# A change to a kernel

A Trainium2 kernel in raw Bass. Each change is traced through the code before it is run; then its result is given, and at the end why.

## The inputs

From the reference program:

~~~python
kernel_name = 'mk_flamingo_gated_d2_seqx_r4_66d0e7'
~~~

The reference program's inputs, by name, type and shape:

~~~text
x: float32 [16, 128, 1024]
ctx_4096: float32 [16, 128, 1024]
mask_1x1xSxS2_bk0: bool [1, 1, 128, 128]
g_xattn: float32 [2]
g_ffn: float32 [2]
L0_xattn_Wq: float32 [512, 128]
L0_xattn_Wk: float32 [512, 128]
L0_xattn_Wv: float32 [512, 128]
L0_xattn_Wo: float32 [128, 512]
L0_xattn_bo: float32 [128]
L0_xattn_g: float32 [1, 128, 1]
L0_ffn_Wb: float32 [1024, 1024]
L0_ffn_bias: float32 [1024]
L0_ffn_Wr: float32 [8, 1024]
L0_ffn_A: float32 [8, 16, 1024]
L0_ffn_Bm: float32 [8, 1024, 16]
L1_xattn_Wq: float32 [1024, 4096]
L1_xattn_Wk: float32 [1024, 1024]
L1_xattn_Wv: float32 [1024, 1024]
L1_xattn_Wo: float32 [4096, 1024]
L1_ffn_weight: float32 [1024, 1024]
L1_ffn_bias: float32 [1024]
L1_ffn_gate_w: float32 [8, 1024]
L1_ffn_in_channel_scale: float32 [8, 1024]
L1_ffn_out_channel_scale: float32 [8, 1024]
~~~

## The kernel

This version passes the check below. Parts that the changes do not touch are left out, as marked.

~~~python
from contextlib import ExitStack
import math
import numpy as np
import concourse.bass as bass
from concourse import mybir
F32 = mybir.dt.float32
F32R = mybir.dt.float32r
U8 = mybir.dt.uint8
U32 = mybir.dt.uint32
ALU = mybir.AluOpType
ACT = mybir.ActivationFunctionType
AX = mybir.AxisListType
P = 128
BANK = 512
FIRST = 1
BATCH, SEQ, DM = 16, 128, 1024
# ... lines 17 to 19 left out
class Arena:
    def __init__(self, nc, prefix, at):
        self.nc, self.prefix, self.at, self.begins = nc, prefix, at, {}
    def __call__(self, name, shape, dt=F32, over=None):
        at = self.at if over is None else self.begins[over]
        self.begins[name] = at
        if over is None:
# ... lines 27 to 34 stand in the diff
    NB = BANK // SEQ
    NGRP = BATCH // NB
    VW = 4
    VC = VW * HD
# ... lines 39 to 44 stand in the diff
        sems.append(nc.alloc_semaphore(name="c_" + name))
        return sems[-1]
# ... lines 47 to 51 left out
    wk = {"lo": sb("wk_lo", [P, KT, HD], F32R), "hi": sb("wk_hi", [P, KT, HD], F32R),
          "raw": sb("wk_raw", [P, KT, HD], over="wk_lo")}
    wv = {"lo": sb("wv_lo", [P, KT, VC], F32R), "hi": sb("wv_hi", [P, KT, VC], F32R),
# ... lines 55 to 61 stand in the diff
    mf, empty, sees = sb("mf", [P, SEQ]), sb("empty", [P, SEQ]), sb("sees", [P, SEQ])
# ... lines 63 to 65 left out
    cx_land = [sem(f"cx_land{i}") for i in range(BATCH)]
# ... lines 67 to 70 left out
    wv_lo_dve, wv_lo_pool = sem("wv_lo_dve"), sem("wv_lo_pool")
# ... lines 72 to 83 stand in the diff
        return j * NGRP + g + 1
    def half(j):
        return j * PER_J // BATCH
    def batch(j, i):
        return (j * PER_J + i) % BATCH
    def bank(u):
        return p_u[(u - 1) % NPS]
    def after(engine, done, count):
        if count > 0:
            engine.wait_ge(done, count)
# ... lines 94 to 99 left out
    sp, pool, act, dve, pe = nc.sync, nc.gpsimd, nc.scalar, nc.vector, nc.tensor
    def load_cx(b):
        sp.dma_start(tokens(b)(cx["raw"]), ctxT[b]).then_inc(cx_land[b], 16)
    def load_wv(q):
        if q > 0:
            sp.wait_ge(made, made_v(q * NKV // 2 - 1, PER_J - 1))
        src = Wv.rearrange("(k p) (q n) -> q p k n", p=P, n=VC)[q]
        for i in range(PIECES):
            sp.dma_start(piece(i)(wv["raw"]), piece(i)(src)).then_inc(wv_land[i], 16)
    def load_wk(j):
        if j > 0:
            sp.wait_ge(made, made_k(j - 1, NGRP - 1))
        sp.dma_start(wk["raw"][:, :, :], Wk.rearrange("(k p) (j n) -> j p k n", p=P, n=HD)[j])\
            .then_inc(wk_land, 16)
    def store_k(j, g):
        n = k_count(j, g)
        sp.wait_ge(k_lo, n)
        sp.dma_start(k_out[g * NKV + j], k_sb[n % 2][:, :, :].bitcast(F32)).then_inc(k_store[n % 2], 16)
    def store_v(j, i):
        n, b = v_count(j, i), batch(j, i)
        first = (b // NB) * NKV + VW * half(j)
        cols = slice((b % NB) * HD, (b % NB + 1) * HD)
# ... lines 122 to 129 stand in the diff
    def cx_round(b):
        act.wait_ge(cx_land[b], 16)
        round_hi(cx, tokens(b)).then_inc(cx_hi, 1)
# ... lines 133 to 136 left out
    def wk_round(j):
        act.wait_ge(wk_land, 16 * (j + 1))
        round_hi(wk, lambda t: t[:, :, :]).then_inc(wk_hi, 1)
# ... lines 140 to 147 stand in the diff
        A(k_sb[n % 2][:, 0, :], k_raw[n % 2][:, 1, :], ACT.Copy).then_inc(k_hi, 1)
    V = nc.vector
    def cx_low_dve(b):
        dve.wait_ge(cx_hi, b + 1)
        low(V, cx, tokens(b)).then_inc(cx_lo_dve, 1)
    def wk_low(j):
        dve.wait_ge(wk_hi, j + 1)
        low(V, wk, lambda t: t[:, :, :]).then_inc(wk_lo, 1)
    def wv_low_dve(q):
        for i in range(1, PIECES, 2):
            dve.wait_ge(wv_hi, PIECES * q + i + 1)
# ... lines 159 to 165 stand in the diff
        n, u = k_count(j, g), made_k(j, g)
        src, mid, r = bank(u), P // 2, rot
        def w(t, lo_, hi_):
            return t[lo_:hi_, :].rearrange("p (o t) -> p o t", o=1).to_broadcast([hi_ - lo_, NB, SEQ])
        def by_batch(t):
            return t.rearrange("p (b t) -> p b t", b=NB)
        dve.wait_ge(made, u)
        if n == 1:
            dve.wait_ge(table_in, 48)
        after(dve, k_store[n % 2], 16 * ((n - 1) // 2))
        V.tensor_tensor(by_batch(k_raw[n % 2][:, 1, :]), by_batch(src[:, :]), w(cos, 0, P), ALU.mult)
        after(dve, rot_done, n - 1)
        V.tensor_tensor(by_batch(r[mid:P, :]), by_batch(src[0:mid, :]), w(sin, 0, mid), ALU.mult)
        V.tensor_tensor(by_batch(r[0:mid, :]), by_batch(src[mid:P, :]), w(sin, mid, P), ALU.mult)\
            .then_inc(emptied, 1)
    G = nc.gpsimd
# ... lines 182 to 188 left out
    def finish_k(j, g):
        n = k_count(j, g)
        t = k_raw[n % 2][:, 1, :]
        pool.wait_ge(emptied, made_k(j, g))
        G.tensor_tensor(t, t, rot[:, :], ALU.add).then_inc(rot_done, 1)
        pool.wait_ge(k_hi, n)
        G.tensor_tensor(k_sb[n % 2][:, 1, :], t, k_sb[n % 2][:, 0, :].bitcast(F32), ALU.subtract)\
            .then_inc(k_lo, 1)
# ... lines 197 to 202 left out
    def value(j, i):
        u, q, b = made_v(j, i), half(j), batch(j, i)
        after(pe, emptied, u - NPS)
        if q == 0:
            cx_ready(b)
        for k in range(KT):
            m, rest = divmod(k, KT // PIECES)
            if b == 0 and rest == 0:
                pe.wait_ge(wv_lo_dve if m % 2 else wv_lo_pool, PIECES // 2 * q + m // 2 + 1)
            for t, (x, w) in enumerate(SPLIT):
                mm = M(bank(u)[:, :], tokens(b)(cx[x])[:, k, :], wv[w][:, k, :],
                       start=(k == 0 and t == 0), stop=(k == KT - 1 and t == 2))
        mm.then_inc(made, 1)
    def key(j, g):
        u = made_k(j, g)
        after(pe, emptied, u - NPS)
        if g == 0:
            pe.wait_ge(wk_lo, j + 1)
        if j == 0:
            for b in range(NB * g, NB * g + NB):
                cx_ready(b)
        for k in range(KT):
            for t, (w, x) in enumerate(SPLIT):
                mm = M(bank(u)[:, :], wk[w][:, k, :], cx[x][g][:, k, :],
                       start=(k == 0 and t == 0), stop=(k == KT - 1 and t == 2))
        mm.then_inc(made, 1)
    def drained(engine, g):
        engine.wait_ge(emptied, made_k(NKV - 1, g))
    def run(early):
        def gpsimd():
            wv_low(0)
            for b in range(8, BATCH):
# ... lines 235 to 239 left out
                            base=0, pattern=[[-1, P]], channel_multiplier=1).then_inc(const_pool, 1)
# ... lines 241 to 252 stand in the diff
            for b in range(1, 4):
                load_cx(b)
            load_wk(0)
            for dst, src in ((cos, cos_t), (sin, sin_t), (m8, mask)):
                sp.dma_start(dst[:, :], src).then_inc(table_in, 16)
# ... lines 258 to 277 stand in the diff
            for b in range(1, 4):
# ... lines 279 to 296 stand in the diff
                dve.wait_ge(table_in, 48)
                V.tensor_copy(mf[:, :], m8[:, :].bitcast(U8)).then_inc(const_dve, 1)
            def mask_turned():
                dve.wait_ge(const_pe, 1)
                V.tensor_copy(keep[:, :], p_m[:, 0:SEQ]).then_inc(const_dve, 1)
            def mask_tables():
# ... lines 303 to 306 left out
                V.tensor_tensor(keep[:, :], keep[:, :], empty[:, :], ALU.add).then_inc(const_dve, 1)
                V.tensor_tensor(cos_q[:, :], cos[:, :], sees[:, :], ALU.mult).then_inc(const_dve, 1)
                V.tensor_tensor(sin_q[:, :], sin[:, :], sees[:, :], ALU.mult).then_inc(const_dve, 1)
            cx_low_dve(0)
            wv_low_dve(0)
# ... lines 312 to 332 stand in the diff
                if j == 1:
# ... lines 334 to 336 left out
# ... lines 337 to 346 stand in the diff
# ... lines 347 to 352 left out
    sems = []
    sb = Arena(nc, "a_", FLOOR)
    def sem(name):
        sems.append(nc.alloc_semaphore(name="a_" + name))
        return sems[-1]
# ... lines 358 to 375 left out
    wq, wk, wb, cc, xn, xT = (part[n] for n in ("wq", "wk", "wb", "cc", "xn", "xT"))
# ... lines 377 to 398 left out
    x_sb = [sb("x0", [P, DM]), x1_, x2_, x3]
# ... lines 400 to 421 left out
    x_store = [sem(f"x_store{i}") for i in range(4)]
    c_land, ct_land, n_store = sem("c_land"), sem("ct_land"), sem("n_store")
    n_hi, n_lo = sem("n_hi"), sem("n_lo")
    vo_in, wqk_in, const_in = sem("vo_in"), sem("wqk_in"), sem("const_in")
    wb_in = [sem(f"wb_in{i}") for i in range(2)]
    made, gates, avo_made, avo_out = sem("made"), sem("gates"), sem("avo_made"), sem("avo_out")
# ... lines 428 to 437 left out
    for u, unit in enumerate(in_turn):
        bank_of[unit] = p_tr[u % 2]
        if u >= 2:
            kind, b, r = in_turn[u - 2]
            bank_free[unit] = (kept[kind], b * UNITS_OF[kind] + r + 1)
    def exists(b):
        return 0 <= b < BATCH
    def after(engine, done, count):
        if count > 0:
            engine.wait_ge(done, count)
# ... lines 448 to 458 left out
    def quad(i):
# ... lines 460 to 466 stand in the diff
    def load_c(b, early=False):
# ... lines 468 to 470 left out
    def load_ct(b, early=False):
# ... lines 472 to 474 left out
    def store_x(b):
        if exists(b):
            sp.wait_ge(x2_done, b + 1)
            sp.dma_start(x_out[b], x_sb[b % 4][:, :]).then_inc(x_store[b % 4], 16)
    def store_n(b):
        if exists(b):
            sp.wait_ge(n_lo, b + 1)
# ... lines 482 to 488 stand in the diff
# ... lines 489 to 492 left out
    def load_wqk():
# ... lines 494 to 505 left out
    def rstd_x(b, early=False):
# ... lines 507 to 514 left out
    def c_lo(b, early=False):
# ... lines 516 to 518 left out
    def xn_lo(b, early=False):
# ... lines 520 to 571 left out
    A = nc.scalar.activation
# ... lines 573 to 642 left out
    def xn_hi(b, early=False):
# ... lines 644 to 647 left out
    def c_hi(b, early=False):
# ... lines 649 to 676 left out
    def moments_x(b, early=False):
# ... lines 678 to 680 left out
    def aggregate_x(b, early=False):
        if exists(b) and (b > 0 or early):
            aggregate("x", b)
    def normal_x(b, early=False):
# ... lines 685 to 921 left out
    def lora_up(b):
        if exists(b):
            pe.wait_ge(kept["t"], b + 1)
# ... lines 925 to 932 stand in the diff
    def first_pool():
        constants()
        rstd_x(0, early=True)
    def first_low():
        wqk_low()
        xn_lo(0, early=True)
# ... lines 939 to 948 stand in the diff
            nonlocal g
            def step(s):
                nonlocal g
                if s == 2:
                    pool.wait_ge(front_over, 4)
                    nc.clear_and_free_semaphores(spent)
                    g = next_stage()
                    pool.sem_inc(cleared, 1)
                if s == 1:
# ... lines 958 to 960 left out
                    nc.gpsimd.tensor_scalar(tgx[:, :], tgx[:, :], gn[:, 0:1], math.sqrt(SEQ), ALU.mult, ALU.mult)\
                        .then_inc(made, 1)
                    nc.gpsimd.tensor_scalar(bo_row[:, :], bo_row[:, :], 1.0 / H, None, ALU.mult).then_inc(made, 1)
                    pool.wait_ge(made, 7)
# ... lines 965 to 967 left out
# ... lines 968 to 997 stand in the diff
                if s == BATCH:
# ... lines 999 to 1002 left out
# ... lines 1003 to 1008 stand in the diff
            sp.dma_start(ar[:, :, 0:ER], AT).then_inc(const_in, 16)
            sp.dma_start(ar[:, :, ER:ER + NE], WrT).then_inc(const_in, 16)
            for k in range(KT):
# ... lines 1012 to 1017 stand in the diff
                    sp.wait_ge(qproj, KT * BATCH)
                    sp.wait_ge(turned["q"], KT * BATCH)
                    sp.wait_ge(out_done, 2 * BATCH)
# ... lines 1021 to 1029 stand in the diff
                if s == 0:
                    act.wait_ge(avo_made, 1)
                    A(avo[:, :, :], blocks(p_k[:, :], H), ACT.Copy).then_inc(avo_out, 1)
                if s == 1:
                    act.wait_ge(const_in, 16 * 9)
# ... lines 1035 to 1041 left out
                q_exp(s, 2)
# ... lines 1043 to 1066 stand in the diff
                q_keep(s, 1)
                k_exp(s, 0)
                xn_hi(s + 1)
# ... lines 1070 to 1086 stand in the diff
                k_keep(s, 0)
# ... lines 1088 to 1099 left out
        def vector():
            dve.sem_inc(front_over, 1)
            def step(s):
# ... lines 1103 to 1155 left out
                if s == BATCH:
                    dve.wait_ge(cleared, 1)
                    g.early["dve"][0]()
            steps(step)
        def tensor():
            front_drained(pe, 1)
            pe.wait_ge(vo_in, 32)
            for h in range(H):
                mm = M(p_k[:, h * P:(h + 1) * P], ke[0:DH, 0, h * P:(h + 1) * P], ke[0:DH, 1, h * P:(h + 1) * P],
                       start=True, stop=True)
            mm.then_inc(avo_made, 1)
            front_drained(pe, 3)
            pe.sem_inc(front_over, 1)
            pe.wait_ge(made, 4)
            def step(s):
                base(s - 2, 4)
# ... lines 1172 to 1231 left out
                n_turn(s - 2, 1)
# ... lines 1233 to 1239 stand in the diff
    NB = BANK // SEQ
    NGRP = BATCH // NB
# ... lines 1242 to 1246 left out
    sb = Arena(nc, "g_", FLOOR)
    def sem(name):
        return nc.alloc_semaphore(name="g_" + name)
# ... lines 1250 to 1252 left out
    wq, xn = split("wq", [P, KT, G * HD]), split("xn", [P, KT, BANK])
    k_sb = sb("k", [P, 2, BANK], F32R)
    q = split("q", [P, G, BANK])
    v_sb = sb("v", [P, 2, BANK], F32R)
# ... lines 1257 to 1260 left out
    wo, at = split("wo", [P, G, DM]), split("at", [P, G, BANK])
    res, tg = sb("res", [P, NB, DM]), sb("tg", [P, 1])
    k = {"hi": k_sb[:, 0, :], "lo": k_sb[:, 1, :]}
    v = {"hi": v_sb[:, 0, :], "lo": v_sb[:, 1, :]}
    wo_last = {t: wq[t][:, :, :].rearrange("p (h a) n -> p h (a n)", h=G) for t in ("raw", "hi", "lo")}
# ... lines 1266 to 1268 left out
    const_in, const_pool, const_act = sem("const_in"), sem("const_pool"), sem("const_act")
    land = {n: [sem(f"{n}_land{i}") for i in range(HALVES)] for n in ("xn", "wq", "wo")}
    k_land, v_land = sem("k_land"), sem("v_land")
    wq_hi, wo_hi = (sem(n + "_hi") for n in ("wq", "wo"))
    wo_lo, wo_lo_dve, wq_lo = sem("wo_lo"), sem("wo_lo_dve"), sem("wq_lo")
# ... lines 1274 to 1281 left out
    layer_over, cleared = sem("layer_over"), sem("cleared")
    Wq_v = Wq.rearrange("(k p) (j n) -> j p k n", p=P, j=NKV)
    Wo_v = Wo.rearrange("(j g p) n -> j p g n", p=P, j=NKV)
    class Step:
        def __init__(self, g, j, first=False, group_start=False, group_end=False, last=False):
            self.g, self.j, self.n = g, j, g * NKV + j
            self.first, self.last = first, last
            self.group_start = group_start and not first
            self.group_end = group_end and not last
            self.j_next = 0 if group_end else j + 1
            self.res_group = g - 1 if self.group_start else g
    def steps(engine, body):
        def group(g, first=False, last=False):
# ... lines 1295 to 1298 left out
        group(0, first=True)
# ... lines 1300 to 1302 left out
    def one(view, i):
        return view[bass.ds(i, 1)].rearrange("o p k n -> (o p) k n")
# ... lines 1305 to 1319 left out
    sp, pool, act, dve, pe = nc.sync, nc.gpsimd, nc.scalar, nc.vector, nc.tensor
    def load_halves(name, buf, src):
        for i in range(HALVES):
            sp.dma_start(half(name, i)(buf["raw"]), half(name, i)(src)).then_inc(land[name][i], 16)
# ... lines 1324 to 1342 left out
    def body_sp(z):
# ... lines 1344 to 1352 stand in the diff
            for b in range(NB - 1):
                store_res(z, b)
        if z.last:
# ... lines 1356 to 1372 left out
    def wo_split(n, m, buf):
        pool.wait_ge(wo_hi, FIRST + n * 4 + m + 1)
        subtract_hi(nc.gpsimd, buf, part("wo", m // 2, m % 2)).then_inc(wo_lo, 1)
# ... lines 1376 to 1386 left out
    def body_pool(z):
# ... lines 1388 to 1399 left out
        early = not z.last
# ... lines 1401 to 1407 left out
        if early:
# ... lines 1409 to 1422 stand in the diff
                rotated(n + 1, i)
                if i == 0:
                    wo_split(n, 3, wo)
    A = nc.scalar.activation
    def round_hi(buf, view):
        return A(view(buf["hi"]), view(buf["raw"]), ACT.Copy)
    def quarters(name, buf, count, done, which):
        for m in which:
            act.wait_ge(land[name][m // 2], 16 * count)
            round_hi(buf, part(name, m // 2, m % 2)).then_inc(done, 1)
# ... lines 1433 to 1439 left out
    def body_act(z):
# ... lines 1441 to 1458 left out
        early = not z.last
# ... lines 1460 to 1462 left out
        if early:
            quarters("wq", wq, n + 2, wq_hi, (0,))
# ... lines 1465 to 1477 stand in the diff
                rot_round(n + 1, i)
                if i == 0:
                    quarters("wo", wo, n + 1, wo_hi, range(4))
    V = nc.vector
    def wo_split_dve(n, m, buf):
        dve.wait_ge(wo_hi, FIRST + n * 4 + m + 1)
        subtract_hi(V, buf, part("wo", m // 2, m % 2)).then_inc(wo_lo_dve, 1)
    def rotate(n, i):
# ... lines 1486 to 1516 left out
    def body_dve(z):
        n = z.n
        def add(*units):
            if not z.first:
                for u in units:
                    add_output(n - 1, u)
# ... lines 1523 to 1534 left out
        add(2)
        normalise(0)
        add(3, 4)
# ... lines 1538 to 1550 stand in the diff
                if i < 3:
                    wo_split_dve(n, i, wo)
    M, T = nc.tensor.matmul, nc.tensor.transpose
    def projection(bank, w, cols, x, fresh=None, rows=range(KT)):
# ... lines 1555 to 1592 left out
    def output(n, u, w, heads_=range(G)):
        b, half_ = u // 2, u % 2
        if heads_[0] == 0:
            if half_ == 0:
                pe.wait_ge(at_lo, FIRST + n * NB + b + 1)
# ... lines 1598 to 1604 stand in the diff
# ... lines 1605 to 1609 left out
    def attend(n, first=False):
# ... lines 1611 to 1633 left out
        attend(z.n, first=z.first)
        if not z.last:
            project(z.n + 1, z.g + 1 if z.group_end else None)
    def first_head():
# ... lines 1638 to 1642 left out
        projection(p_proj[0], wq, slice(0, HD), xn).then_inc(q_proj, 1)
    def second_head():
        projection(p_proj[1], wq, slice(HD, 2 * HD), xn, rows=range(KT // 2))
    def second_head_rest():
# ... lines 1647 to 1653 stand in the diff
# ... lines 1654 to 1656 left out
            pool.wait_ge(layer_over, 4)
            nc.clear_and_free_semaphores(spent)
            f = next_stage()
            pool.sem_inc(cleared, 1)
            steps(pool, body_pool)
# ... lines 1662 to 1673 stand in the diff
            for b in range(NB):
                sp.wait_ge(y_added, FIRST + (NGRP * NKV - 1) * NU + 2 * b + 2)
                sp.dma_start(x_out[(NGRP - 1) * NB + b], res[:, b, :]).then_inc(res_out[b], 16)
            for b in range(NB):
# ... lines 1678 to 1697 stand in the diff
                f.early["dve"][u]()
                add_output(NGRP * NKV - 1, u)
            f.early["dve"][NU]()
        def tensor():
# ... lines 1702 to 1708 stand in the diff
                output(last, u, wo_last)
                if u == 1:
                    pe.wait_ge(attn_done, FIRST + NGRP * NKV * NB)
                f.early["pe"][u]()
# ... lines 1713 to 1719 stand in the diff
    PAIR = 2 * SEQ
    NP = BATCH // 2
    RING = 10
# ... lines 1723 to 1731 stand in the diff
    eps, half_neg = sb("eps", [P, 1]), sb("half_neg", [P, 1])
    of_hi, of_raw = sb("of_hi", [NS, 1]), sb("of_raw", [NS, 1])
# ... lines 1734 to 1741 left out
    sb = Arena(nc, "f_", FLOOR + 64 * 1024)
# ... lines 1743 to 1745 left out
    for i in range(2):
# ... lines 1747 to 1755 stand in the diff
    w = sb("w", [P, KT, DM], F32R)
    w_raw = sb("w_raw", [P, KT, DM], over="w")
    sc3 = sb("sc3", [NS, 2, DM], F32R)
# ... lines 1759 to 1767 left out
    x_store = [sem(f"x_store{i}") for i in range(RING)]
# ... lines 1769 to 1777 left out
    def after(engine, done, count):
        if count > 0:
            engine.wait_ge(done, count)
# ... lines 1781 to 1784 left out
    sp, pool, act, dve, pe = nc.sync, nc.gpsimd, nc.scalar, nc.vector, nc.tensor
    def load_x(b):
        sp.dma_start(x_sb[b % RING][:, :], x_in[b]).then_inc(x_land[b % RING], 16)
    def first_loads():
        load_x(0)
        load_x(1)
        sp.dma_start(gw[:, :, :], gate_wT).then_inc(gw_in, 16)
# ... lines 1792 to 1800 stand in the diff
        pool.wait_ge(aggregated, b + 1)
        after(pool, xn_done, b - 1)
        G.tensor_tensor(rstd[i][:, :], mv[i][:, 1:2], eps[:, :], ALU.add).then_inc(eps_added, 1)
# ... lines 1804 to 1834 left out
    A = nc.scalar.activation
# ... lines 1836 to 1887 left out
    def norm(b):
        i = b % 2
        x = x_sb[b % RING]
        dve.wait_ge(x_land[b % RING], 16 * (b // RING) + 16)
        after(dve, aggregated, b - 1)
        for h in range(2):
            V.bn_stats(stats[i][:, h, :], x[:, half(h)]).then_inc(moments, 1)
        dve.wait_ge(moments, 2 * b + 2)
        after(dve, eps_added, b - 1)
        after(dve, xn_done, b - 1)
        V.bn_aggr(mv[i][:, :], stats[i][:, :, :]).then_inc(aggregated, 1)
    def norm_apply(b):
        i = b % 2
        dve.wait_ge(aggregated, b + 1)
        dve.wait_ge(rstd_done, b + 1)
        after(dve, turned, 2 * (b - 2) + 2)
        V.tensor_scalar(xn[i][:, :], x_sb[b % RING][:, :], mv[i][:, 0:1], rstd[i][:, 0:1],
                        ALU.subtract, ALU.mult).then_inc(xn_done, 1)
# ... lines 1906 to 1943 left out
    def first_scales():
        dve.wait_ge(scale_hi, 1)
        dve.wait_ge(masks, 4)
        V.tensor_scalar(sc_raw[:, :, :], sc_raw[:, :, :], of_raw[:, 0:1], None, ALU.mult)\
            .then_inc(scale_part, 1)
        dve.wait_ge(scale_part, 1)
        V.scalar_tensor_tensor(out=sc3[:, :, :], in0=sc_hi[:, :, :].bitcast(F32), scalar=of_hi[:, 0:1],
                               in1=sc_raw[:, :, :], op0=ALU.mult, op1=ALU.add).then_inc(scale_done, 1)
# ... lines 1952 to 1957 left out
    def first_maxima():
        route_max(0)
        route_max(1)
# ... lines 1961 to 2027 left out
# ... lines 2028 to 2035 stand in the diff
        for u in range(4):
# ... lines 2037 to 2045 stand in the diff
            for b in range(2, 6):
# ... lines 2047 to 2049 left out
            G.tensor_scalar(tgb[:, :], tgb[:, :], tg[:, 0:1], None, ALU.mult).then_inc(bias_done, 1)
# ... lines 2051 to 2053 left out
            for p in range(NP):
# ... lines 2055 to 2059 left out
                if p + 1 < NP:
# ... lines 2061 to 2069 stand in the diff
                sp.dma_start(x_out[b], x_sb[b % RING][:, :]).then_inc(x_store[b % RING], 16)
                if b >= 1 and b - 1 + RING < BATCH:
                    sp.wait_ge(x_store[b - 1], 16)
# ... lines 2073 to 2075 left out
        def scalar():
# ... lines 2077 to 2082 left out
            for p in range(NP):
# ... lines 2084 to 2097 left out
                if p + 1 < NP:
# ... lines 2099 to 2108 stand in the diff
                route_share(b)
            for b in range(4, 6):
                norm(b)
# ... lines 2112 to 2184 left out
def flamingo_layers(nc, a, out):
    def scratch(name, shape):
        return nc.dram_tensor(name, shape, F32, kind="Internal").ap()
# ... lines 2188 to 2192 left out
    pairs = [stack.enter_context(nc.psum_tensor(f"pair{i}", [P, 2 * BANK], F32)) for i in range(4)]
# ... lines 2194 to 2196 left out
    kv_sems, run_kv, front_drained = key_value_stage(nc, banks, kept_tiles, a["ctxT"], a["L1_Wk"], a["L1_Wv"], a["mask"],
                                                     a["cos"], a["sin"], k_split, v_split)
    first = linear_attention_moe_stage(nc, banks, pairs, a["x"], a["ctx"], a["ctxT"], a["L0_WqT"], a["L0_WkT"],
# ... lines 2200 to 2202 left out
    later = {}
    def make_second():
        later["second"] = gqa_stage(nc, banks, kept_tiles, x2, xnT, k_split, v_split, a["gate_x1"], a["L1_Wq"],
                                    a["L1_Wo"], x3)
        return later["second"]
    def make_third():
# ... lines 2209 to 2211 left out
    keys_values, layer0 = run_kv(first.early), first.run(kv_sems, make_second, front_drained)
    block = stack.enter_context(nc.Block())
    @block.gpsimd
# ... lines 2215 to 2223 stand in the diff
        for stage in (keys_values, layer0, later["attention"], later["ffn"]):
# ... lines 2225 to 2279 left out
~~~

## The check

Each version is built for the chip and then run in the instruction-level simulator with its race detector on. The run must end, and the outputs must be finite and agree with the reference within bounds. A version can fail by a data race, a semaphore race, a deadlock, NaN or inf, wrong values, a read of memory that it has not written, or a refusal by the build. The simulator fills memory that was never written with NaN and refuses most reads of bytes that still belong to an earlier tile. The race detector takes semaphore waits and drains, with what follows from them, as order. Queue order serves between TensorE's matmuls and transposes, except in the row-tile case below; on another engine it does not order a compute instruction's write after an earlier compute instruction's read, whatever the distance. It also counts as data races, when nothing orders them, two engines on one PSUM bank and 32-partition quadrant, reads included; two matmuls from different row tiles of one tiling mode into one bank and quadrant; and two Pool instructions in which different Q7 cores both read or both write the same 16 partitions, the cores being counted from each operand's start partition. A wait on an engine's compute instruction covers its earlier compute instructions. Most reads of SBUF or PSUM bytes last written under another tensor's name are refused, padding included.

## Change 1, to the kernel above

~~~diff
--- before.py
+++ after.py
@@ -27,8 +27,8 @@
             self.at = at + -(-4 * math.prod(shape[1:]) // 32) * 32
         return self.nc.alloc_sbuf_tensor_at(self.prefix + name, shape, dt, offset=at)
 class Stage:
-    def __init__(self, early, run, sems=()):
-        self.early, self.run, self.sems = early, run, sems
+    def __init__(self, early, run, sems=(), over=None):
+        self.early, self.run, self.sems, self.over = early, run, sems, over
 SPLIT = (("hi", "hi"), ("hi", "lo"), ("lo", "hi"))
 def key_value_stage(nc, banks, kept_tiles, ctxT, Wk, Wv, mask, cos_t, sin_t, k_out, v_out):
     HD, NKV = 128, 8
@@ -39,6 +39,7 @@
     PER_J = BATCH * NKV // VW // NKV
     PIECES = 4
     NPS = 4
+    NV = 4
     sb = Arena(nc, "c_", FLOOR)
     sems = []
     def sem(name):
@@ -55,7 +56,7 @@
           "raw": sb("wv_raw", [P, KT, VC], over="wv_lo")}
     k_sb = [sb(f"k{i}", [P, 2, BANK], F32R) for i in range(2)]
     k_raw = [sb(f"k_raw{i}", [P, 2, BANK], over=f"k{i}") for i in range(2)]
-    v_sb = [sb(f"v{i}", [P, 2, VC], F32R) for i in range(2)]
+    v_sb = [sb(f"v{i}", [P, 2, VC], F32R) for i in range(NV)]
     rot = sb("rot", [P, BANK])
     cos, sin = sb("cos", [P, SEQ]), sb("sin", [P, SEQ])
     m8 = sb("m8", [P, SEQ // 4], U32)
@@ -72,12 +73,16 @@
     made, emptied = sem("made"), sem("emptied")
     v_hi, rot_done, k_hi, k_lo = sem("v_hi"), sem("rot_done"), sem("k_hi"), sem("k_lo")
     k_store = [sem(f"k_store{i}") for i in range(2)]
-    v_store = [sem(f"v_store{i}") for i in range(2)]
+    v_store = [sem(f"v_store{i}") for i in range(NV)]
     const_pool, const_dve, const_pe = sem("const_pool"), sem("const_dve"), sem("const_pe")
+    EACH = [("v", i) for i in range(PER_J)] + [("k", g) for g in range(NGRP)]
+    LAST = [("v", 0), ("v", 1), ("k", 0), ("k", 1), ("v", 2), ("v", 3), ("k", 2), ("k", 3)]
+    def units(j):
+        return LAST if j == NKV - 1 else EACH
     def made_v(j, i):
-        return j * (PER_J + NGRP) + i + 1
+        return j * (PER_J + NGRP) + units(j).index(("v", i)) + 1
     def made_k(j, g):
-        return j * (PER_J + NGRP) + PER_J + g + 1
+        return j * (PER_J + NGRP) + units(j).index(("k", g)) + 1
     def v_count(j, i):
         return j * PER_J + i + 1
     def k_count(j, g):
@@ -122,8 +127,8 @@
         sp.wait_ge(emptied, made_v(j, i))
         for m in range(2):
             sp.dma_start(v_out[first:first + VW].rearrange("w p s n -> p w s n")[:, :, m, cols],
-                         v_sb[n % 2][:, m, :].bitcast(F32).rearrange("p (w n) -> p w n", w=VW))\
-                .then_inc(v_store[n % 2], 16)
+                         v_sb[n % NV][:, m, :].bitcast(F32).rearrange("p (w n) -> p w n", w=VW))\
+                .then_inc(v_store[n % NV], 16)
     A = nc.scalar.activation
     def round_hi(buf, view):
         return A(view(buf["hi"]), view(buf["raw"]), ACT.Copy)
@@ -140,8 +145,8 @@
     def v_round(j, i):
         n = v_count(j, i)
         act.wait_ge(made, made_v(j, i))
-        after(act, v_store[n % 2], 32 * ((n - 1) // 2))
-        A(v_sb[n % 2][:, 0, :], bank(made_v(j, i))[:, :], ACT.Copy).then_inc(v_hi, 1)
+        after(act, v_store[n % NV], 32 * ((n - 1) // NV))
+        A(v_sb[n % NV][:, 0, :], bank(made_v(j, i))[:, :], ACT.Copy).then_inc(v_hi, 1)
     def k_round(j, g):
         n = k_count(j, g)
         act.wait_ge(rot_done, n)
@@ -159,7 +164,7 @@
             low(V, wv, piece(i)).then_inc(wv_lo_dve, 1)
     def v_low(j, i):
         dve.wait_ge(v_hi, v_count(j, i))
-        t = v_sb[v_count(j, i) % 2]
+        t = v_sb[v_count(j, i) % NV]
         V.tensor_tensor(t[:, 1, :], bank(made_v(j, i))[:, :], t[:, 0, :].bitcast(F32), ALU.subtract)\
             .then_inc(emptied, 1)
     def rotate(j, g):
@@ -241,12 +246,14 @@
             for j in range(NKV):
                 if j == NKV - 1:
                     early["pool"][0]()
-                for g in range(NGRP):
-                    finish_k(j, g)
-                    if j == NKV - 1 and 1 <= g < 3:
-                        early["pool"][g]()
-                    if g == 0 and j == NKV // 2 - 1:
+                for kind, i in units(j):
+                    if kind == "k":
+                        finish_k(j, i)
+                    if (kind, i) == ("k", 0) and j == NKV // 2 - 1:
                         wv_low(1)
+                    if (kind, i) == ("k", 1) and j == NKV - 1:
+                        early["pool"][1]()
+                        early["pool"][2]()
         def sync():
             load_cx(0)
             load_wv(0)
@@ -258,20 +265,25 @@
             for b in range(4, BATCH):
                 load_cx(b)
             for j in range(NKV):
-                for i in range(PER_J):
-                    store_v(j, i)
-                if j == NKV // 2 - 1:
-                    load_wv(1)
-                for g in range(NGRP):
-                    if j == NKV - 1 and g < 2:
-                        sp.wait_ge(made, made_k(j, g))
-                        early["sync"][g]()
-                    store_k(j, g)
-                if j + 1 < NKV:
-                    load_wk(j + 1)
+                for kind, i in units(j):
+                    if kind == "v":
+                        store_v(j, i)
+                        if i == PER_J - 1 and j == NKV // 2 - 1:
+                            load_wv(1)
+                        if i == PER_J - 1 and j == NKV - 2:
+                            early["sync"][0]()
+                        continue
+                    if i == NGRP - 1 and j + 1 < NKV:
+                        load_wk(j + 1)
+                    if i == 0 and j == NKV - 1:
+                        for g in range(2):
+                            sp.wait_ge(made, made_k(j, g))
+                            early["sync"][g + 1]()
+                    store_k(j, i)
             for i in range(2):
                 sp.wait_ge(k_store[i], 16 * NKV * NGRP // 2)
-                sp.wait_ge(v_store[i], 32 * NKV * PER_J // 2)
+            for i in range(NV):
+                sp.wait_ge(v_store[i], 32 * NKV * PER_J // NV)
         def scalar():
             cx_round(0)
             wv_round(0)
@@ -279,18 +291,22 @@
                 cx_round(b)
             wk_round(0)
             for j in range(NKV):
-                for i in range(PER_J):
-                    v_round(j, i)
-                    if j == 0:
-                        for b in range(3 * i + 4, 3 * i + 7):
-                            cx_round(b)
-                    if j > 0 and i == 0:
-                        wk_round(j)
-                for g in range(NGRP):
-                    k_round(j, g)
-                    if j == NKV - 1 and g < 3:
-                        early["act"][g]()
-                    if g == 0 and j == NKV // 2 - 1:
+                for kind, i in units(j):
+                    if kind == "v":
+                        v_round(j, i)
+                        if j == 0:
+                            for b in range(3 * i + 4, 3 * i + 7):
+                                cx_round(b)
+                        if j > 0 and i == 0:
+                            wk_round(j)
+                        if j == NKV - 1 and i == 2:
+                            early["act"][0]()
+                        if j == NKV - 1 and i == 3:
+                            early["act"][1]()
+                            early["act"][2]()
+                        continue
+                    k_round(j, i)
+                    if i == 0 and j == NKV // 2 - 1:
                         wv_round(1)
         def vector():
             def mask_rows():
@@ -312,21 +328,22 @@
             for b in range(1, 4):
                 cx_low_dve(b)
             for j in range(NKV):
-                for i in range(PER_J):
-                    v_low(j, i)
-                    if j == 0:
-                        cx_low_dve(4 + i)
-                    if i == 1:
-                        wk_low(j)
-                if j < 3:
-                    (mask_rows, mask_turned, mask_tables)[j]()
-                if j == NKV - 1:
-                    early["dve"][0]()
-                for g in range(NGRP):
-                    rotate(j, g)
-                    if g == 0 and j == NKV // 2 - 1:
+                for kind, i in units(j):
+                    if kind == "v":
+                        v_low(j, i)
+                        if j == 0:
+                            cx_low_dve(4 + i)
+                        if i == (0 if j == NKV - 1 else 1):
+                            wk_low(j)
+                        if i == PER_J - 1 and j < 3:
+                            (mask_rows, mask_turned, mask_tables)[j]()
+                        if i == PER_J - 1 and j == NKV - 2:
+                            early["dve"][0]()
+                        continue
+                    rotate(j, i)
+                    if i == 0 and j == NKV // 2 - 1:
                         wv_low_dve(1)
-                    if j == NKV - 1 and g == 1:
+                    if i == 1 and j == NKV - 1:
                         early["dve"][1]()
         def tensor():
             for j in range(NKV):
@@ -337,10 +354,11 @@
                 if j == 2:
                     pe.wait_ge(const_dve, 2)
                     M(p_m[:, 0:SEQ], ones[:, :], keep[:, :], start=True, stop=True).then_inc(const_pe, 1)
-                for i in range(PER_J):
-                    value(j, i)
-                for g in range(NGRP):
-                    key(j, g)
+                for kind, i in units(j):
+                    if kind == "v":
+                        value(j, i)
+                    else:
+                        key(j, i)
         return {"gpsimd": gpsimd, "sync": sync, "scalar": scalar, "vector": vector, "tensor": tensor}
     return sems, run, drained
 def linear_attention_moe_stage(nc, banks, pairs, x_in, c_in, cT_in, WqT, WkT, Wv, WoT, bo, g_norm, gate_x, gate_f, WbT, bias, AT, WrT,
@@ -460,7 +478,7 @@
         return slice(4 * i, 4 * i + 4)
     sp, pool, act, dve, pe = nc.sync, nc.gpsimd, nc.scalar, nc.vector, nc.tensor
     def load_x(b, early=False):
-        if exists(b) and (b > 0 or early):
+        if exists(b) and (b > 1 or early):
             after(sp, x_store[b % 4], 16 * (b // 4))
             after(sp, LN["2"]["done"], b - 3)
             sp.dma_start(x_sb[b % 4][:, :], x_in[b]).then_inc(x_land[b % 4], 16)
@@ -482,7 +500,8 @@
             sp.dma_start(xnT_out[b], x2T[:, :, :, :].bitcast(F32)).then_inc(n_store, 16)
     def step(s):
         load_x(s + 1)
-        store_n(s - 4)
+        if s != BATCH:
+            store_n(s - 4)
         store_x(s - 2)
         load_c(s + 1)
         load_ct(s + 1)
@@ -925,8 +944,9 @@
             for h in range(2):
                 mm = M(p_y[:, half(h)], hT[:, :], bm[:, half(h)], start=False, stop=True)
             mm.then_inc(y_done, 1)
+    def first_x():
+        load_x(0, early=True)
     def first_loads():
-        load_x(0, early=True)
         load_vo()
         load_c(0, early=True)
         load_ct(0, early=True)
@@ -939,10 +959,14 @@
     def first_moments():
         moments_x(0, early=True)
         aggregate_x(0, early=True)
-    early = {"sync": (first_loads, load_wqk),
+    early = {"sync": (first_x, first_loads, load_wqk),
              "act": (lambda: c_hi(0, early=True), wqk_hi_parts, lambda: xn_hi(0, early=True)),
              "dve": (first_moments, lambda: normal_x(0, early=True)),
              "pool": (first_pool, lambda: c_lo(0, early=True), first_low)}
+    def stored(engine):
+        for i in range(4):
+            engine.wait_ge(x_store[i], 16 * BATCH // 4)
+        engine.wait_ge(n_store, 16 * BATCH)
     def run(spent, next_stage, front_drained):
         g = None
         def gpsimd():
@@ -968,30 +992,30 @@
                 q_norm(s, 0)
                 w2_bias(s - 1)
                 c_lo(s)
-                if s == 0:
+                if s == 1:
                     wb_lo(0)
                 x_lo(s - 2)
-                if s == 0:
+                if s == 1:
                     wb_lo(1)
                 q_norm(s, 1)
-                if s == 0:
+                if s == 1:
                     wb_lo(2)
                 rstd_x(s + 1)
                 q_norm(s, 2)
-                if s == 0:
+                if s == 1:
                     wb_lo(3)
                 q_norm(s, 3)
-                if s == 0:
+                if s == 1:
                     wb_lo(4)
                 xn_lo(s + 1)
                 norm_power(s - 1)
-                if s == 0:
+                if s == 1:
                     wb_lo(5)
                 add_bias(s - 2)
-                if s == 0:
+                if s == 1:
                     wb_lo(6)
                 norm_scale(s - 1, 0)
-                if s == 0:
+                if s == 1:
                     wb_lo(7)
                 q_norm(s, 4)
                 norm_scale(s - 1, 1)
@@ -1003,6 +1027,7 @@
             steps(step)
         def sync():
             sp.sem_inc(front_over, 1)
+            load_x(1, early=True)
             for dst, src in ((gn, g_norm), (tgx, gate_x), (gate_sb, gate_f), (bo_row, bo), (tgb, bias), (prio_sb, prio),
                              (bm, BmT)):
                 sp.dma_start(dst[:, :], src).then_inc(const_in, 16)
@@ -1012,6 +1037,7 @@
                 sp.dma_start(raw["wb"][:, k, :], WbT[k * P:(k + 1) * P, :]).then_inc(wb_in[k // 4], 16)
             for s in range(0, BATCH + 3 + 1):
                 if s == BATCH:
+                    store_n(s - 4)
                     sp.wait_ge(cleared, 1)
                     sp.wait_ge(gathered, KT * BATCH)
                     g.early["sync"][0]()
@@ -1021,9 +1047,6 @@
                     sp.wait_ge(n_store, 16 * 4)
                     g.early["sync"][1]()
                 step(s)
-            for i in range(4):
-                sp.wait_ge(x_store[i], 16 * BATCH // 4)
-            sp.wait_ge(n_store, 16 * BATCH)
         def scalar():
             act.sem_inc(front_over, 1)
             def step(s):
@@ -1043,24 +1066,24 @@
                 x_hi(s - 2)
                 lora_keep(s - 2)
                 c_hi(s)
-                if s == 0:
+                if s == 1:
                     wb_hi(0)
                 route_exp(s - 2)
                 q_exp(s, 3)
                 out_keep(s - 1, 0)
-                if s == 0:
+                if s == 1:
                     wb_hi(1)
                 out_keep(s - 1, 1)
-                if s == 0:
+                if s == 1:
                     wb_hi(2)
                 out_square(s - 1)
                 if s == BATCH:
                     act.wait_ge(cleared, 1)
                     g.early["act"][0]()
-                if s == 0:
+                if s == 1:
                     wb_hi(3)
                 n_keep(s - 3, 0)
-                if s == 0:
+                if s == 1:
                     wb_hi(4)
                 q_keep(s, 0)
                 q_exp(s, 4)
@@ -1070,17 +1093,17 @@
                 k_exp(s, 1)
                 n_keep(s - 3, 1)
                 n_round(s - 3)
-                if s == 0:
+                if s == 1:
                     wb_hi(5)
                 q_exp(s, 5)
                 q_keep(s, 2)
                 k_exp(s, 2)
                 q_exp(s, 6)
                 h_keep(s - 2)
-                if s == 0:
+                if s == 1:
                     wb_hi(6)
                 q_keep(s, 3)
-                if s == 0:
+                if s == 1:
                     wb_hi(7)
                 k_exp(s, 3)
                 q_keep(s, 4)
@@ -1233,7 +1256,7 @@
                 k_project(s + 1, 2)
             steps(step)
         return {"gpsimd": gpsimd, "sync": sync, "scalar": scalar, "vector": vector, "tensor": tensor}
-    return Stage(early, run, sems)
+    return Stage(early, run, sems, stored)
 def gqa_stage(nc, banks, kept_tiles, x_in, xnT, k_in, v_in, gate, Wq, Wo, x_out):
     HD, NH, NKV = 128, 32, 8
     G = NH // NKV
@@ -1344,9 +1367,9 @@
         n = z.n
         if not z.last:
             sp.wait_ge(q_proj, FIRST + n * NR + NR)
+            load_halves("wq", wq, one(Wq_v, z.j_next))
             if z.group_end:
                 load_xn(z.g + 1)
-            load_halves("wq", wq, one(Wq_v, z.j_next))
             sp.wait_ge(s_done, FIRST + n * NB + NB)
             load_k(n + 1)
         if z.group_start:
@@ -1409,14 +1432,15 @@
             wq_split(n + 1, 0)
             wq_split(n + 1, 1)
         mask_probs(3)
+        if z.last:
+            for m in range(1, 4):
+                wo_split(n, m, wo_last)
         attn_split(1)
         prob_split(3)
         if early:
             wq_split(n + 1, 2)
             wq_split(n + 1, 3)
         attn_split(2)
-        if z.last:
-            wo_split(n, 3, wo_last)
         attn_split(3)
         if not z.last:
             for i in range(NR):
@@ -1465,13 +1489,13 @@
         softmax(3)
         if early:
             quarters("wq", wq, n + 2, wq_hi, (1,))
+        if z.last:
+            quarters("wo", wo_last, n + 1, wo_hi, range(4))
         attn_hi(1)
         softmax_hi(3)
         if early:
             quarters("wq", wq, n + 2, wq_hi, (2, 3))
         attn_hi(2)
-        if z.last:
-            quarters("wo", wo_last, n + 1, wo_hi, range(4))
         attn_hi(3)
         if not z.last:
             for i in range(NR):
@@ -1538,13 +1562,10 @@
         normalise(1)
         add(5)
         normalise(2)
+        add(6, 7)
         if z.last:
             wo_split_dve(n, 0, wo_last)
-        add(6, 7)
         normalise(3)
-        if z.last:
-            wo_split_dve(n, 1, wo_last)
-            wo_split_dve(n, 2, wo_last)
         if not z.last:
             for i in range(NR):
                 rotate(n + 1, i)
@@ -1598,7 +1619,9 @@
             pe.wait_ge(y_added, FIRST + n * NU + max(u - 1, 0))
         for h in heads_:
             if u == 0:
-                if h < 3:
+                if w is wo_last:
+                    pe.wait_ge(*((wo_lo, FIRST + n + h) if h else (wo_lo_dve, FIRST + n * 3 + 1)))
+                elif h < 3:
                     pe.wait_ge(wo_lo_dve, FIRST + n * 3 + h + 1)
                 else:
                     pe.wait_ge(wo_lo, FIRST + n + 1)
@@ -1647,7 +1670,7 @@
         projection(p_proj[1], wq, slice(HD, 2 * HD), xn, rows=range(KT // 2, KT)).then_inc(q_proj, 1)
     early = {"sync": (first_wq, first_xn), "act": (first_act,), "pool": (first_pool,), "dve": (first_dve,),
              "pe": (first_head, second_head, second_head_rest)}
-    def run(spent, next_stage):
+    def run(spent, next_stage, layer_stored):
         f = None
         def gpsimd():
             nonlocal f
@@ -1662,12 +1685,13 @@
             pool.wait_ge(q_proj, FIRST + NGRP * NKV * NR)
             f.early["pool"][0]()
         def sync():
-            sp.sem_inc(layer_over, 1)
             sp.dma_start(tg[:, :], gate).then_inc(const_in, 16)
             load_k(0)
             load_v(0)
             for b in range(NB):
                 sp.dma_start(res[:, b, :], x_in[b]).then_inc(res_in, 16)
+            layer_stored(sp)
+            sp.sem_inc(layer_over, 1)
             steps(sp, body_sp)
             sp.wait_ge(cleared, 1)
             f.early["sync"][0]()
@@ -1678,20 +1702,20 @@
                 sp.wait_ge(res_out[b], 16 * NGRP)
         def scalar():
             act.sem_inc(layer_over, 1)
-            act.wait_ge(const_in, 16)
-            A(tg[:, :], tg[:, :], ACT.Tanh).then_inc(const_act, 1)
             act.wait_ge(const_pool, FIRST + 1)
             A(ones_r[:, :], ones[:, :], ACT.Copy).then_inc(const_act, 1)
             for i in range(NR):
                 rot_round(0, i)
+            act.wait_ge(const_in, 16)
+            A(tg[:, :], tg[:, :], ACT.Tanh).then_inc(const_act, 1)
             steps(act, body_act)
             act.wait_ge(cleared, 1)
             f.early["act"][0]()
         def vector():
             dve.sem_inc(layer_over, 1)
-            dve.wait_ge(const_act, FIRST + 1)
             for i in range(NR):
                 rotate(0, i)
+            dve.wait_ge(const_act, FIRST + 2)
             steps(dve, body_dve)
             dve.wait_ge(cleared, 1)
             for u in range(NU):
@@ -1702,7 +1726,7 @@
             pe.sem_inc(layer_over, 1)
             last = NGRP * NKV - 1
             project(0, heads_=range(2, G))
-            pe.wait_ge(const_act, FIRST + 2)
+            pe.wait_ge(const_act, FIRST + 1)
             steps(pe, body_pe)
             pe.wait_ge(cleared, 1)
             for u in range(NU):
@@ -1713,7 +1737,7 @@
         return {"gpsimd": gpsimd, "sync": sync, "scalar": scalar, "vector": vector, "tensor": tensor}
     def outputs_added(engine):
         engine.wait_ge(y_added, FIRST + NGRP * NKV * NU)
-    return Stage(early, run, outputs_added)
+    return Stage(early, run, (), outputs_added)
 def sign_ffn_stage(nc, banks, x_in, gate, signW, bias, gate_wT, in_scale3, out_scale3, x_out):
     NE = 8
     NS = 3 * NE
@@ -1723,9 +1747,8 @@
     def sem(name):
         return nc.alloc_semaphore(name="f_" + name)
     sb = Arena(nc, "f_", FLOOR + 32 * 1024)
-    x_sb = {i: sb(f"x{i}", [P, DM]) for i in range(3)}
+    x_sb = {i: sb(f"x{i}", [P, DM]) for i in range(5)}
     xn = [sb(f"xn{i}", [P, DM]) for i in range(2)]
-    sc_hi = sb("sc_hi", [NS, 2, DM], F32R)
     gw = sb("gw", [P, KT, NE])
     ident = sb("ident", [P, P])
     tg = sb("tg", [P, 1])
@@ -1747,9 +1770,10 @@
         xs_hi.append(sb(f"xs_hi{i}", [P, KT, PAIR], F32R))
         xs_lo.append(sb(f"xs_lo{i}", [P, KT, PAIR], F32R))
         osc.append(sb(f"osc{i}", [P, 4, BANK]))
+    sc_hi = sb("sc_hi", [NS, 2, DM], F32R, over="xs_hi1")
     tgb = sb("tgb", [P, DM])
     sb = Arena(nc, "f_", FLOOR)
-    for i in range(3, RING):
+    for i in range(5, RING):
         x_sb[i] = sb(f"x{i}", [P, DM])
     y = [sb(f"y{i}", [P, BANK]) for i in range(2)]
     sb = Arena(nc, "f_", FLOOR + 166 * 1024)
@@ -1792,9 +1816,10 @@
         sp.dma_start(tg[:, :], gate).then_inc(gate_in, 16)
         sp.dma_start(sc_raw[:, 0, :], in_scale3).then_inc(scale_in, 16)
         sp.dma_start(sc_raw[:, 1, :], out_scale3).then_inc(scale_in, 16)
+        load_x(2)
+        load_x(3)
         for k in range(KT):
             sp.dma_start(w_raw[:, k, :], signW[k * P:(k + 1) * P, :]).then_inc(w_in[k], 16)
-        load_x(2)
     G = nc.gpsimd
     def rstd_of(b):
         i = b % 2
@@ -2028,8 +2053,8 @@
     def first_routing():
         turn_routing(0)
         turn_routing(1)
+    def first_in_scales():
         pe.wait_ge(scale_done, 1)
-    def first_in_scales():
         for u in range(4):
             in_scale(0, u)
     def first_out_scales():
@@ -2037,9 +2062,18 @@
             out_scale(0, u)
     def nothing():
         pass
+    def first_scales_maxima():
+        first_scales()
+        first_maxima()
+    def second_norms():
+        norm(2)
+        norm(3)
+    def second_applies():
+        norm_apply(2)
+        norm_apply(3)
     early = {"sync": (first_loads,), "pool": (first_pool,), "act": (first_act,),
-             "dve": (first_norms, first_applies, nothing, first_maxima, first_shares, first_scales, first_xs, nothing,
-                     nothing),
+             "dve": (first_norms, first_applies, nothing, first_scales_maxima, first_shares, nothing, first_xs,
+                     second_norms, second_applies),
              "pe": (nothing, first_turns, first_logits, nothing, first_routing, first_in_scales, first_out_scales, nothing)}
     def run(outputs_added):
         def gpsimd():
@@ -2061,9 +2095,9 @@
                     add_bias(2 * p + 2)
                     add_bias(2 * p + 3)
         def sync():
-            load_x(3)
+            load_x(4)
             sp.dma_start(tgb[:, :], bias).then_inc(bias_in, 16)
-            for b in range(4, RING):
+            for b in range(5, RING):
                 load_x(b)
             for b in range(BATCH):
                 sp.wait_ge(added, 2 * b + 2)
@@ -2099,10 +2133,6 @@
                     scale_out(p + 1, 2)
                     scale_out(p + 1, 3)
         def vector():
-            for b in range(2, 4):
-                norm(b)
-            for b in range(2, 4):
-                norm_apply(b)
             for b in range(2, 4):
                 route_max(b)
             for b in range(2, 4):
@@ -2215,9 +2245,9 @@
     def _(_):
         keys_values["gpsimd"]()
         layer0["gpsimd"]()
-        later["attention"] = later["second"].run(first.sems, make_third)
+        later["attention"] = later["second"].run(first.sems, make_third, first.over)
         later["attention"]["gpsimd"]()
-        later["ffn"] = later["third"].run(later["second"].sems)
+        later["ffn"] = later["third"].run(later["second"].over)
         later["ffn"]["gpsimd"]()
     @block.sync
     def _(_):
~~~

### Trace

1. Hunks in order.
- `Stage` gains `over`.
- `NV = 4`; `v_sb` goes from two to four tiles of [P, 2, 512]; `v_store` goes from 2 to 4 semaphores.
- `units(j)` gives `EACH`, or `LAST` for j = 7; `made_v` and `made_k` index into it.
- `store_v`, `v_round`, `v_low` use `% NV`.
- The five key/value engine loops walk `units(j)`; early calls move.
- Layer 0: `load_x(1)` becomes early, `first_x` is split off, `store_n(12)` moves ahead of the `cleared` wait, the `wb` splits go from s = 0 to s = 1, and the final store waits move into `stored`.
- Attention: `load_halves("wq")` goes before `load_xn`; the last `wo` split is redistributed over `wo_lo` and `wo_lo_dve`; the start constants are reordered; `layer_stored(sp)` comes before `layer_over`.
- FFN: x tiles 3 and 4 move to the lower arena, `sc_hi` lies over `xs_hi1`, and norms 2 and 3 become early.

2. Value ring. n runs 1 to 32. `after(act, v_store[n % NV], 32 * ((n - 1) // NV))` gives n = 4: 0, n = 5: 32, n = 18: 128, n = 32: 224. Each use stores twice, 32 per round, and slot 0 takes n = 4, 8, ..., 32. n = 32 is the eighth use, and 224 is seven rounds. The end wait is 32 * 32 / 4 = 256, eight rounds. Two DMAs share one semaphore, but only their full sum is awaited. Closed.

3. Unit numbers at j = 7, base 56. v0 = 57, v1 = 58, k0 = 59, k1 = 60, v2 = 61, v3 = 62, k2 = 63, k3 = 64. PE, DVE and ACT all walk this list, so `made` and `emptied` rise in the same order. `bank(u)` is `p_u[(u - 1) % NPS]`: 57 and 61 use p_u[0], 58 and 62 use p_u[1], 59 and 63 use p_u[2], 60 and 64 use p_u[3]. Inside the stage each unit waits `after(pe, emptied, u - NPS)`, so bank reuse is covered: 61 waits for 57 and 64 waits for 60.

4. Can the new early order deadlock? ACT runs v_round 0, wk_round, v_round 1, k_round 0 and 1, v_round 2, `c_hi`, v_round 3, wqk, `xn_hi`. `c_hi` and wqk need the loads issued by sp after made 59 and 60. `xn_hi` needs `normal_x`, which DVE does after rotate(7, 1). That rotate waits for `rot_done` 29, a Pool add in finish_k(7, 0). Pool's early[0] needs the DVE moments, done at j = 6 once x0 is loaded; sp loads x0 after store_v(6, 3). Pool early[1] and [2] wait on ACT, and ACT does not need k(7, 2) before them. `wk_low(7)` after v_low 0 needs `wk_round(7)`, which ACT does after v_round 0. No cycle in these lines.

5. `load_wk(j + 1)` now precedes store_k(j, 3), with the wait `made_k(j, 3)` kept, so `wk["raw"]` over `wk_lo` is free by then. `load_wv(1)` waits for made_v(3, 3) = 28. Closed.

6. Who uses `made_k` outside the stage? `drained` does: `engine.wait_ge(emptied, made_k(NKV - 1, g))`. The layer 0 tensor stream has `front_drained(pe, 1)`, then `pe.wait_ge(vo_in, 32)`, then eight matmuls into `p_k[:, h * P:(h + 1) * P]`, 1024 fp32 columns, two banks. Before the change, made_k(7, 1) was 56 + 4 + 1 + 1 = 62. That released p_u[0] and p_u[1], the banks of 61 and 62. After it, the value is 60. Does anything else order 61 and 62 before `p_k`? PE's last key waits for emptied 64 - 4 = 60, so the new drain wait adds nothing. `vo_in` comes from `first_loads`, which sp issues after made 59, independent of emptied 61 or 62. `front_drained(pe, 3)` = 64 comes only after the `p_k` matmuls.

7. Who still reads those banks? `A(v_sb[n % NV][:, 0, :], bank(made_v(j, i))[:, :], ACT.Copy)` for v(7, 2) and v(7, 3), and `V.tensor_tensor(t[:, 1, :], bank(made_v(j, i))[:, :], ...)` with `.then_inc(emptied, 1)`. Those DVE reads produce emptied 61 and 62. DVE reaches them after rotate(7, 1) and `normal_x`; ACT has `c_hi` between them. Nothing shown makes PE wait.

8. Is `p_k` on p_u[0:2]? The tile assignment line is left out. Its wait before the change selected exactly emptied 62: two banks beyond what PE had already waited for, while 63 and 64 were left for the later `front_drained(pe, 3)`. A two-bank tile matches p_u[0] and p_u[1]. On p_u[2:4] the old wait would not have covered it, and on the other four banks it would need no bank drain. The placement is an inference, but it is the one these lines support. The Trainium skill's PSUM page says a TensorE write and a ScalarE or VectorE read on one bank and quadrant at once is a collision, and that the hardware does not arbitrate. So a `p_k` write with `start=True` is unordered with the reads of v(7, 2) and v(7, 3).

9. Early SBUF loads. `first_x` loses its made_k(7, 0) wait, and `first_loads` now runs while v(7, 2) and v(7, 3) still read `wv`. The layer 0 tile addresses are left out, so no finding, only added exposure.

10. Layer 0 remainder. `load_x(1)` has no wait with b = 1, and sync had no wait between the constants and step 0, so its order is unchanged. The `wb` splits at s = 1 precede the `base` calls that read them. `store_n(12)` is issued once, at s = 16. Closed.

11. `layer_stored(sp)` precedes sp's `layer_over`, and Pool clears only at 4, so no cleared semaphore is awaited later. The `res` loads read x2[0..3]: load_x(4) to load_x(7) each waited for 16 on `x_store[b % 4]`, so the DRAM writes are ordered. Whether `k`, `v` or `res` overlie the last store sources rests on lines left out.

12. Attention counts, n = 31. Head 0 waits for `wo_lo_dve` FIRST + 94, and DVE made 93 + 1. Heads 1 to 3 wait for `wo_lo` FIRST + 32, 33, 34, and Pool made 31 + 3. `const_act`: ones is first (FIRST + 1, PE), tanh second (FIRST + 2, DVE). All match.

13. FFN. norm(3) finds x3 from `first_loads`. norm_apply(2) waits for `rstd_done` 3, by Pool work that waits for norm(2), which DVE does in early[7], before early[8]. Arena: two more x tiles add 8192 bytes and `sc_hi` removes 8192, so `xn` to `tg` end where they did. `sc_hi` over `xs_hi1` is written early, at an address that is partly left out. No cycle appears.

14. The leading finding is steps 6 to 8: the reordered last head lowers `front_drained(pe, 1)` from 62 to 60, so layer 0's first PSUM writes are unordered with the ACT and DVE reads of units 61 and 62. It is met first, at the stage seam, and should be reported on any schedule because no semaphore path exists. The SBUF overlaps of steps 9, 11 and 13, if real, would mostly be the same kind. The forecast is a data race on a PSUM bank, with the placement of `p_k` the remaining uncertainty.

Verdict before the run: it fails with a data race (chance of passing: 17 in 100).

### Result

The version failed with a data race.

~~~text
PsumBankConflict: PSUM bank conflict (core 0): PE WRITE(pair0) and the earlier Activation READ(pair0) both use PSUM bank 0, partitions 0-31, and nothing orders them: the earlier instruction is Activation instruction #93 and engine PE is only synchronized with Activation instructions through #90.
Prior Instruction I-3178 : ACT Activation wait:S[c_v_store3]>=224 out=[dt.float32r@c_v3_77_set:[[1024, 128], [1, 512]]] in=[dt.float32@pair0_set:[[1024, 128], [1, 512]], 0, 1, 0] func=ActivationFunctionType.Copy  update:S[c_v_hi]++1
Current Instruction I-12792 :  PE Matmult wait:S[a_vo_in]>=32 out=[dt.float32@pair0_set:[[1024, 128], [1, 128]]] in=[dt.float32@a_ke_87_set+1024:[[4096, 64], [1, 128]], dt.float32@a_ke_87_set:[[4096, 64], [1, 128]]] start_tensor_calc=True stop_tensor_calc=True tile_size=(64, 128) tile_position=(0, 0) 
~~~

## Trying a fix

Steps 6 to 8 found it: Activation's `v_store3>=224` read is v(7, 2), unit 61, in pair0; PE's `vo_in>=32` matmul had waited only for `emptied` 60. `drained` must name bank g's last unit, 61 + g, whatever order `LAST` gives; no other printed line reads `made_k` as a bank number.

~~~diff
--- before.py
+++ after.py
@@ -233,5 +233,5 @@
         mm.then_inc(made, 1)
     def drained(engine, g):
-        engine.wait_ge(emptied, made_k(NKV - 1, g))
+        engine.wait_ge(emptied, NKV * (PER_J + NGRP) - NPS + g + 1)
     def run(early):
         def gpsimd():
~~~

The drain counts become 61 to 64, so `front_drained(pe, 1)` waits for 62. DVE reaches that count after `v_low` has waited for `v_hi`, which orders both engines' reads of units 61 and 62 before the matmul. Neither waits for this PE matmul in the printed lines, so no deadlock is expected. The early loads after `made` 59 and 60, and the FFN and attention overlays on left-out addresses, could still hide a second race. Chance of passing: 82 in 100.

The patched version passed the check.

The run confirms that `emptied` 62 before the `p_k` matmuls is enough for the check; the patched version was not run on a chip. The patch cures the fault. In the printed lines it gives up only the overlap of those matmuls with the last value reads, and `LAST` stays. One sentence before the run was wrong: Activation does wait for these matmuls, by `act.wait_ge(avo_made, 1)` in layer 0's step 0. That wait comes after its reads of units 61 and 62, so it closes no cycle. The waits for `made_k(j, g)` before `early["sync"][g + 1]()` also fell, from 61 and 62 to 59 and 60; the run reported nothing there.

## Why change 1 failed

A wait that stands for "these banks are empty" has to be ordered after the last reader of each bank, directly or through other waits. Before the change values came before keys, so key 1's number happened to cover both banks of `p_k`; `vo_in` never did, since the printed waits before its loads reach only `made` 59 and `emptied` 58 (61 and 60 before the change). The PSUM rule of step 8 makes a chip exposed too (not run), and an early write could destroy values not yet read.

The trace in hindsight. The forecast was right, and steps 6 to 8 decided it. Step 8 inferred where `p_k` lies; the message settles that for unit 61.

Step 1 is false in "x tiles 3 and 4 move to the lower arena": they leave the arena at `FLOOR` for the one at `FLOOR + 32 * 1024`. Step 10 is false in "its order is unchanged": `load_x(1, early=True)` now precedes the constant loads it used to follow, harmlessly. Step 13 is false in "`xn` to `tg` end where they did": the two added x tiles push both `xn` tiles up by 8192 bytes, and only `gw`, `ident` and `tg`, which came after `sc_hi`, keep their places.

Steps 9, 11 and 13 rested partly on left-out addresses or lines. They named no firm second fault, and the patched version keeps those lines.

To carry over. When units are reordered in a stage that reuses PSUM banks, recompute every wait that names a unit as a stand-in for "these banks are drained", inside the stage or after it, and check which banks' last readers it still covers.
